# A change to a kernel

A Trainium2 kernel in raw Bass. Each change is traced through the code before it is run; then its result is given, and at the end why.

## The inputs

From the reference program:

~~~python
kernel_name = 'mk_lm_tower_d1_tok_ids1024_r4_537f68'
~~~

The reference program's inputs, by name, type and shape:

~~~text
x: int32 [32, 128]
L0_tok_w: float32 [50257, 256]
L0_attn_w: float32 [256, 1024]
L0_attn_u: float32 [256, 1024]
L0_attn_bias: float32 [1024]
L0_ffn_input_patterns: float32 [2048, 256]
L0_ffn_process_input_weights: float32 [1024, 2048]
L0_ffn_process_values: float32 [1024, 128]
L0_ffn_output_input_weights: float32 [2048, 128]
L0_ffn_output_patterns: float32 [2048, 256]
~~~

## The kernel

This version passes the check below. Parts that the changes do not touch are left out, as marked.

~~~python
from contextlib import ExitStack
import concourse.bass as bass
from concourse import mybir
F32 = mybir.dt.float32
F32R = mybir.dt.float32r
F16 = mybir.dt.float16
BF16 = mybir.dt.bfloat16
I32 = mybir.dt.int32
I16 = mybir.dt.int16
U16 = mybir.dt.uint16
U32 = mybir.dt.uint32
ALU = mybir.AluOpType
ACT = mybir.ActivationFunctionType
AX_X = mybir.AxisListType.X
P = 128
EPS = 1e-5
def lm_tower(nc, x, tok_w, attn_w, attn_u, attn_bias, in_pat, proc_in_w, proc_val, out_in_w, out_pat, out):
    T, B = x.shape
    D = tok_w.shape[1]
    G4 = attn_w.shape[1]
    H = G4 // 4
    NI, NP = in_pat.shape[0], proc_in_w.shape[0]
    DV = proc_val.shape[1]
    NO = out_in_w.shape[0]
    K_IN, K_PROC, K_OUT = max(NI // 8, 64), max(NP // 8, 32), max(NO // 8, 64)
    KC = D // P
    NCH = NI // P
    PAIRS = T // 2
    Q = P // T
    NQ, PQ, OQ = NI // Q, NP // Q, NO // Q
    PT = NP // P
    GRP = NCH // 2
    STEP_GRP = GRP // 2
    FB = 4
    UPPER, LOWER = 7, 8
    ROUNDS = 1 + UPPER + LOWER + 1
    STAGED = 8
    EARLY = 6
    assert B == P and H == D and KC == 2 and Q == 4 and NCH == PAIRS == 16 and PT == 8
    ctx = ExitStack()
    with ctx:
        def sb(name, shape, dt=F32, stack=ctx):
            return stack.enter_context(nc.sbuf_tensor(name, shape, dt))
        def sem(name):
            return ctx.enter_context(nc.semaphore(name))
        hx = sb("hx", [P, T, D])
        proc_wT = sb("proc_wT", [P, NCH, NP])
        sums = sb("sums", [P, 4, Q, T])
        ident = sb("ident", [P, P])
        same_row = sb("same_row", [P, P])
        same_row16 = sb("same_row16", [P, P], F16)
        same_rowr = sb("same_rowr", [P, T], F32R)
# ... lines 53 to 102 left out
        pat_nat = proc_wT[:, 8:12, :].rearrange("p a (b d) -> p (a b) d", d=D)
        with ExitStack() as late:
            opat = sb("opat", [P, NO // P, D], F32, late)
            pval = sb("pval", [P, PT, DV + 1], F32, late)
            out_w_nat = sb("out_w_nat", [P, NO // P, DV], F32, late)
            out_wT = sb("out_wT", [P, NO], F32, late)
            vals = sb("vals", [P, NQ], F32, late)
# ... lines 110 to 117 left out
            eq = sb("eq", [P, NQ], F16, late)
            cum = sb("cum", [P, NQ], F16, late)
            rank = sb("rank", [P, NQ], F16, late)
            ge_w = sb("ge_w", [P, NQ], F32, late)
            masked = sb("masked", [P, NQ], F32, late)
            expd = sb("expd", [P, PQ], F32, late)
            selT = sb("selT", [P, NQ], F32, late)
# ... lines 125 to 132 left out
            thr = sb("thr", [P, 1], F32, late)
            lim = sb("lim", [P, 1], F32, late)
# ... lines 135 to 137 left out
            rmax_all = sb("rmax_all", [1, P], F32, late)
            nmax = sb("nmax", [P, 1], F32, late)
            preload = sb("preload", [P, 1], F32, late)
            part = sb("part", [P, DV + 1], F32, late)
            rden = sb("rden", [P, T], F32, late)
            aggT = sb("aggT", [P, T], F32, late)
            res_hi = sb("res_hi", [P, D], F32R, late)
            res_lo = sb("res_lo", [P, D], F32R, late)
        bank = [ctx.enter_context(nc.psum_tensor(f"bank{n}", [P, 512], F32)) for n in range(8)]
# ... lines 147 to 151 left out
        idx_in, w_in, u_in, bias_in, pat_in, piw_in, tail_in = map(
            sem, ["idx_in", "w_in", "u_in", "bias_in", "pat_in", "piw_in", "tail_in"])
        gathered = [sem(f"gathered{t}") for t in range(EARLY)]
        gathered_rest = sem("gathered_rest")
        zeroed_c, stats_seen = sem("zeroed_c"), sem("stats_seen")
        nexted, chose = map(sem, ["nexted", "chose"])
        built, ones_in = map(sem, ["built", "ones_in"])
        zeroed, consts, idx_cast, idx_T, idx_done = map(sem, ["zeroed", "consts", "idx_cast", "idx_T", "idx_done"])
        w_split, u_split, w_added, w_summed, w_shifted = map(
            sem, ["w_split", "u_split", "w_added", "w_summed", "w_shifted"])
        w_his, u_his = map(sem, ["w_his", "u_his"])
        patT_done, patT_his, patT_los = map(sem, ["patT_done", "patT_his", "patT_los"])
        gates_if, gates_og = map(sem, ["gates_if", "gates_og"])
# ... lines 165 to 174 left out
        pe_tail, act_tail, dve_tail = map(sem, ["pe_tail", "act_tail", "dve_tail"])
        counted, totaled, stepped = map(sem, ["counted", "totaled", "stepped"])
        canded, counted_act = map(sem, ["canded", "counted_act"])
        row_ps, row_added, stored = map(sem, ["row_ps", "row_added", "stored"])
        block = ctx.enter_context(nc.Block())
        def flat(ap):
            return ap.rearrange("p a b -> p (a b)")
        @block.sync
        def _(sp):
            sp.dma_start(idx_rows[:], x).then_inc(idx_in, 16)
            sp.dma_start(bias_nat[:], attn_bias.rearrange("(a n) -> a n", a=1)).then_inc(bias_in, 16)
            sp.dma_start(w_nat, attn_w.rearrange("(k p) n -> p k n", p=P)).then_inc(w_in, 16)
            sp.wait_ge(gathered[0], 16)
            sp.wait_ge(gathered[1], 16)
            sp.dma_start(u_nat, attn_u.rearrange("(k p) n -> p k n", p=P)).then_inc(u_in, 16)
            sp.dma_start(pat_nat, in_pat.rearrange("(c p) d -> p c d", p=P)).then_inc(pat_in, 16)
            def load_piw(i):
                sp.dma_start(proc_wT[:, i, :].rearrange("p (a n) -> p a n", a=PT),
                             proc_in_w[:, i * P:(i + 1) * P].rearrange("(a p) n -> p a n", p=P)).then_inc(piw_in, 16)
            for i in range(STAGED):
                load_piw(i)
            sp.wait_ge(patT_los, GRP)
            for i in range(STAGED, NCH):
                load_piw(i)
            sp.wait_ge(gates_og, T)
            sp.dma_start(pval[:, :, 0:DV], proc_val.rearrange("(c p) d -> p c d", p=P)).then_inc(tail_in, 16)
            sp.dma_start(out_w_nat[:], out_in_w.rearrange("(c p) d -> p c d", p=P)).then_inc(tail_in, 16)
            sp.dma_start(opat[:], out_pat.rearrange("(c p) d -> p c d", p=P)).then_inc(tail_in, 16)
            for n in range(T // 4):
                sp.wait_ge(row_added, 2 * (n + 1))
                sp.dma_start(out[4 * n:4 * n + 4].rearrange("t b d -> b t d"), hx[:, 4 * n:4 * n + 4, :]
                             ).then_inc(stored, 16)
            sp.wait_ge(stored, 16 * (T // 4))
        @block.gpsimd
        def _(pool):
            pool.memset(ident[:], 0.0).then_inc(zeroed, 1)
            pool.memset(minus_half[:], -0.5).then_inc(consts, 1)
            pool.memset(minus_ones[:], -1.0).then_inc(consts, 1)
            pool.wait_ge(zeroed, 1)
            pool.affine_select(out=ident[:], in_=ident[:], compare_op=ALU.not_equal, fill=1.0, base=0,
                               pattern=[[-1, P]], channel_multiplier=1).then_inc(consts, 1)
            pool.memset(ones[:], 1.0).then_inc(consts, 1)
            pool.wait_ge(idx_done, 1)
            def pow_rstd(n):
                pool.wait_ge(eps_done, n + 1)
                pool.tensor_tensor(rstd[:], var_eps[:], minus_half[:], ALU.pow).then_inc(rstd_done, 1)
            due = {4: 0, 5: 1, 12: 2, 22: 3, 31: 4}
            for t in range(T):
                if t in due:
                    pow_rstd(due[t])
                pool.indirect_dma_start(hx[:, t, :], None, tok_w, bass.IndirectOffsetOnAxis(ap=idx[:, t:t + 1], axis=0)
                                        ).then_inc(gathered[t] if t < EARLY else gathered_rest, 16)
            with pool.Fori(len(due), T + 2) as n:
                pow_rstd(n)
            pool.wait_ge(gates_og, T)
            pool.memset(pval[:, :, DV:DV + 1], 1.0).then_inc(ones_in, 1)
            n = 0
            def build(ins, then=False):
                nonlocal n
                ins.then_inc(built, 1)
                n += 1
                if then:
                    pool.wait_ge(built, n)
            build(pool.memset(same_row[:], 0.0))
            build(pool.memset(minus_before[:], 0.0), then=True)
            for d in range(-(Q - 1), Q):
                build(pool.affine_select(out=same_row[:], in_=same_row[:], compare_op=ALU.not_equal, fill=1.0,
                                         base=T * d, pattern=[[-1, P]], channel_multiplier=1), then=True)
            for d in range(1, Q):
                build(pool.affine_select(out=minus_before[:], in_=minus_before[:], compare_op=ALU.not_equal, fill=-1.0,
                                         base=T * d, pattern=[[-1, P]], channel_multiplier=1), then=True)
            build(pool.tensor_copy(same_row16[:], same_row[:]))
            build(pool.tensor_copy(minus_before16[:], minus_before[:]))
            build(pool.tensor_scalar(minus_half_row16[:], same_row[:], -0.5, None, ALU.mult))
            build(pool.tensor_scalar(half_row16[:], same_row[:], 0.5, None, ALU.mult))
            build(pool.tensor_copy(same_rowr[:], same_row[:, 0:T]))
            for j in range(4):
                for d in range(4):
                    build(pool.memset(digit_tab[:, LOWER, j, d:d + 1], float((4 * d + j) * 4 ** (LOWER - 1))))
            pool.wait_ge(built, n)
            for m in range(LOWER - 1, -1, -1):
                build(pool.tensor_scalar(flat(digit_tab[:, m, 0:4, :]), flat(digit_tab[:, m + 1, 0:4, :]), 0.25, None,
                                         ALU.mult), then=True)
            build(pool.tensor_scalar(digit_tab[:, :, 4, :], digit_tab[:, :, 3, :], -0.5, None, ALU.add))
            build(pool.memset(neg_cand[:], -16384.5))
            build(pool.memset(cnt[:, 0:1], 1024.0))
            for j, N in enumerate((NQ, PQ)):
                build(pool.memset(half_n[:, j:j + 1], N / 2))
            for j, (N, k) in enumerate(((NI, K_IN), (NP, K_PROC), (NO, K_OUT))):
                build(pool.memset(lim_n[:, j:j + 1], (k - N / 2) / Q))
                build(pool.memset(k_of[:, j, 0:2], float(k)))
                build(pool.memset(k_of[:, j, 2:3], float(N - k + 1)))
        BUILT = 2 + (2 * Q - 1) + (Q - 1) + 5 + 16 + LOWER + 1 + 2 + 2 + 9
        @block.tensor
        def _(pe):
            def tr(o, i):
                return pe.transpose(o, i, ident[:])
            def x_transposes(t):
                pe.wait_ge(xn_done, t + 1)
                if not (isinstance(t, int) and t == 0):
                    pe.wait_ge(xT_los, t)
                for k in range(KC):
                    last = tr(xT_ps[:, k, :], xn[:, k * P:(k + 1) * P])
                last.then_inc(xT_done, 1)
            def x_products(t, alone=False):
                pe.wait_ge(xT_his, t + 1)
                pe.wait_ge(xT_los, t + 1)
# ... lines 282 to 293 left out
            def h_transposes(t):
                pe.wait_ge(h_done, t + 1)
                for k in range(KC):
                    last = tr(hT_ps[:, k, :], h2[:, k * P:(k + 1) * P])
                last.then_inc(hT_done, 1)
            def h_products(t):
                pe.wait_ge(hT_his, t)
                for half in range(2):
                    cols = slice(half * 512, half * 512 + 512)
                    for n, (a, b) in enumerate(((hT_hi, u_hi), (hT_hi, u_lo), (hT_lo, u_hi))):
                        if half == 0 and n == 2:
                            pe.wait_ge(hT_los, t)
                        for k in range(KC):
                            last = pe.matmul(gates[half][:], a[:, k, :], b[:, k, cols], start=False,
                                             stop=n == 2 and k == KC - 1)
                    last.then_inc((gates_if, gates_og)[half], 1)
            def y_transposes(i):
                pe.wait_ge(yn_done, i * 2)
                for s in range(2):
                    for k in range(KC):
                        last = tr(yT_ps[:, k, s, :], yn[:, s, k * P:(k + 1) * P])
                last.then_inc(yT_done, 1)
# ... lines 316 to 329 left out
            def pattern_transposes(g):
                if g >= FB:
                    pe.wait_ge(patT_los, g - FB + 1)
                for c in range(2):
                    for k in range(KC):
                        last = tr(ffn_ps[g % FB][:, (c * 2 + k) * P:(c * 2 + k + 1) * P],
                                  pat_nat[:, 2 * g + c, k * P:(k + 1) * P])
                last.then_inc(patT_done, 1)
# ... lines 338 to 388 left out
            pe_n = [0]
            def told(ins):
                pe_n[0] += 1
                ins.then_inc(pe_tail, 1)
            def values_back(src, chunks):
                for g in range(chunks):
                    last = tr(bank[5][:, g * P:(g + 1) * P], src[:, g * P:(g + 1) * P])
                told(last)
            def search(n, between=()):
                tot = bank[6]
                def total(cols, *terms):
                    for m, (weights, c) in enumerate(terms):
                        last = pe.matmul(tot[:, cols], weights, c, start=m == 0, stop=m == len(terms) - 1)
                    return last
                half = (same_row16[:], half_n[:, n % 2:n % 2 + 1])
                between = list(between)
                for r in range(ROUNDS):
                    pe.wait_ge(counted, ROUNDS * n + r + 1)
                    if r == 0:
                        total(slice(0, 2), (same_row16[:], cnt[:, 1:3]))
                        pe.wait_ge(counted_act, ROUNDS * n + r + 1)
                        last = total(slice(2, 3), half, (minus_half_row16[:], cnt_act[:]),
                                     (minus_half_row16[:], cnt[:, 1:2]), (minus_half_row16[:], cnt[:, 1:2]))
                    elif r < ROUNDS - 1:
                        total(slice(0, 3), (same_row16[:], cnt[:]))
                        pe.wait_ge(counted_act, ROUNDS * n + r + 1)
                        last = total(slice(3, 4), half, (minus_half_row16[:], cnt_act[:]))
                    else:
                        pe.wait_ge(counted_act, ROUNDS * n + r + 1)
                        last = total(slice(0, 1), (same_row16[:], lim_n[:, n:n + 1]), (half_row16[:], cnt_act[:]),
                                     (half_row16[:], cnt_tie[:]), (minus_before16[:], cnt_tie[:]))
                    last.then_inc(totaled, 1)
                    if between and r < ROUNDS - 1:
                        between.pop(0)()
                assert not between
# ... lines 424 to 429 left out
            def piw_transposes(i):
                def run():
                    if i == 0:
                        pe.wait_ge(piw_in, 16 * NCH)
                    if i >= 2:
                        pe.wait_ge(qT_kept, i - 1)
                    for a in range(PT):
                        last = tr(bank[2 * (i % 2) + a // 4][:, a % 4 * P:(a % 4 + 1) * P],
                                  proc_wT[:, i, a * P:(a + 1) * P])
                    last.then_inc(qT_done, 1)
                return run
            def out_w_transposes(b):
                def run():
                    if b == 0:
                        pe.wait_ge(tail_in, 48)
                        pe.wait_ge(qT_kept, NCH)
                    for a in range(4):
                        last = tr(bank[b][:, a * P:(a + 1) * P], out_w_nat[:, 4 * b + a, :])
                    if b == 3:
                        told(last)
                return run
            search(0, [piw_transposes(i) for i in range(NCH)])
            pe.wait_ge(dve_tail, 2)
            values_back(masked, 4)
            pe.wait_ge(dve_tail, 3)
            pe.wait_ge(qT_kept, NCH)
            for n in range(NCH):
                c, g = n // 4, n % 4
                for j in range(Q):
                    last = pe.matmul(bank[7][T * j:T * (j + 1), 0:PQ], selT[:, g * P + c * T:g * P + (c + 1) * T],
                                     proc_wT[:, n, j * PQ:(j + 1) * PQ], start=n == 0, stop=n == NCH - 1,
                                     tile_position=(0, T * j))
            told(last)
            def rmax_transpose():
                pe.wait_ge(dve_tail, 4)
                told(pe.transpose(bank[4][0:1, 0:P], rmax[:], ident[:]))
            def rmax_spread():
                pe.wait_ge(dve_tail, 5)
                told(pe.matmul(bank[4][:, 256:257], rmax_all[0:1, :], ident[0:1, 0:1], start=True, stop=True))
            search(1, [lambda: None, rmax_transpose, lambda: None, lambda: None, rmax_spread]
                   + [out_w_transposes(b) for b in range(4)])
            pe.wait_ge(dve_tail, 7)
            values_back(masked, 2)
            pe.wait_ge(dve_tail, 8)
            pe.wait_ge(ones_in, 1)
            for h in range(2):
                for c in range(Q):
                    last = pe.matmul(bank[7][T * c:T * (c + 1), 0:DV + 1], selT[:, h * P + c * T:h * P + (c + 1) * T],
                                     pval[:, 2 * c + h, :], start=h == 0, stop=h == 1, tile_position=(0, T * c))
            told(last)
            pe.wait_ge(dve_tail, 9)
            pe.matmul(bank[4][:, 0:T], part[:, 0:DV], same_row[:, 0:T], start=True, stop=True)
            told(pe.matmul(bank[4][:, 64:64 + T], part[:, DV:DV + 1].to_broadcast([P, P]), same_row[:, 0:T],
                           start=True, stop=True))
            pe.wait_ge(dve_tail, 10)
            for j in range(Q):
                last = pe.matmul(bank[7][T * j:T * (j + 1), :], aggT[:], out_wT[:, j * OQ:(j + 1) * OQ],
                                 start=True, stop=True, tile_position=(0, T * j))
            told(last)
            search(2)
            pe.wait_ge(dve_tail, 11)
            values_back(masked, 4)
            pe.wait_ge(dve_tail, 12)
            for g in range(4):
                for c in range(Q):
                    last = pe.matmul(bank[7][T * c:T * (c + 1), 0:D], selT[:, g * P + c * T:g * P + (c + 1) * T],
                                     opat[:, 4 * c + g, :], start=g == 0, stop=g == 3, tile_position=(0, T * c))
            told(last)
            pe.wait_ge(dve_tail, 13)
            for n in range(T // 2):
                if n >= 4:
                    pe.wait_ge(row_added, n - 3)
                for r in range(2):
                    row = same_rowr[:, 2 * n + r:2 * n + r + 1].to_broadcast([P, P])
                    pe.matmul(bank[n % 4][:, r * D:(r + 1) * D], row, res_hi[:], start=True, stop=False)
                    last = pe.matmul(bank[n % 4][:, r * D:(r + 1) * D], row, res_lo[:], start=False, stop=True)
                last.then_inc(row_ps, 1)
        @block.scalar
        def _(act):
            def copy(o, i):
                return act.activation(o, i, ACT.Copy)
            def gate_tanhs(t):
                act.wait_ge(gates_if, t + 1)
                act.activation(t_if[:], gates[0][:], ACT.Tanh, scale=0.5).then_inc(tanh_if, 1)
                act.wait_ge(gates_og, t + 1)
                act.activation(t_g[:], gates[1][:, H:2 * H], ACT.Tanh).then_inc(tanh_g, 1)
                act.activation(t_o[:], gates[1][:, 0:H], ACT.Tanh, scale=0.5).then_inc(tanh_o, 1)
            def x_hi(t):
                act.wait_ge(xT_done, t + 1)
                act.activation(flat(xT_hi[:]), flat(xT_ps), ACT.Copy, bias=1.0).then_inc(xT_his, 1)
            def gelu(i, g, free):
                n = (i - 1) * GRP + g
                act.wait_ge(ffn_done, n + 1)
                if free:
                    act.wait_ge(summed, n - FB + 1)
                act.activation(gelu_out[:, g % FB].rearrange("p a b -> p (a b)"), ffn_ps[g % FB][:],
                               ACT.Gelu).then_inc(gelu_done, 1)
            def y_hi(i):
                act.wait_ge(yT_done, i)
                copy(yT_hi[:].rearrange("p k s b -> p (k s b)"), yT_ps.rearrange("p k s b -> p (k s b)")
                     ).then_inc(yT_his, 1)
# ... lines 531 to 552 left out
                act.wait_ge(w_shifted, half + 1)
                copy(w_hi[:, :, half * 512:half * 512 + 512], w_nat[:, :, half * 512:half * 512 + 512]
                     ).then_inc(w_his, 1)
            x_hi(0)
            act.wait_ge(u_in, 16)
            act.activation(flat(u_hi[:]), flat(u_nat), ACT.Copy, scale=0.5).then_inc(u_his, 1)
            for s in range(2):
                step(0, s, "first")
# ... lines 561 to 570 left out
            def counts(n, N, between=lambda r: None):
                for r in range(ROUNDS):
                    act.wait_ge(canded, ROUNDS * n + r + 1)
                    if r == ROUNDS - 1:
                        values, bias = vals, thr[:]
                    else:
                        values = v_top[:].bitcast(I16) if r == 0 else w_top if r <= UPPER else w_low
                        bias = neg_cand[:] if r == 0 else cand[:, 4:5]
                    act.activation(act_met[:, 0:N], values[:, 0:N], ACT.Sign, scale=-1.0, bias=bias,
                                   accum_out=cnt_act[:]).then_inc(counted_act, 1)
                    if r < ROUNDS - 1:
                        between(r)
            def keep_piw(i):
                act.wait_ge(qT_done, i + 1)
                for h in range(2):
                    last = copy(proc_wT[:, i, h * 512:(h + 1) * 512], bank[2 * (i % 2) + h][:])
                last.then_inc(qT_kept, 1)
            with nc.allow_low_precision(reason="whole numbers up to 512 are exact in float16"):
                act.wait_ge(built, BUILT)
                counts(0, NQ, lambda r: keep_piw(r - 1) if r else None)
                for i in range(ROUNDS - 2, NCH):
                    keep_piw(i)
                act.wait_ge(pe_tail, 3)
                act.wait_ge(dve_tail, 2)
                act.activation(vals[:, 0:PQ], bank[7][:, 0:PQ], ACT.Gelu).then_inc(act_tail, 1)
                def between(r):
                    if r == 6:
                        act.wait_ge(dve_tail, 6)
                        act.activation(expd[:], vals[:, 0:PQ], ACT.Exp, bias=nmax[:]).then_inc(act_tail, 1)
                    if r == 9:
                        act.activation(preload[:], nmax[:], ACT.Gelu)
                    if r == 10:
                        act.wait_ge(pe_tail, 6)
                    if 10 <= r < 14:
                        last = copy(out_wT[:, (r - 10) * 512:(r - 9) * 512], bank[r - 10][:])
                        if r == 13:
                            last.then_inc(act_tail, 1)
                counts(1, PQ, between)
                act.wait_ge(pe_tail, 10)
                act.wait_ge(dve_tail, 7)
                act.activation(vals[:], bank[7][:], ACT.Gelu).then_inc(act_tail, 1)
                counts(2, NQ)
        @block.vector
        def _(dve):
# ... lines 615 to 621 left out
            own = [0]
            def own_step(ins):
                own[0] += 1
                ins.then_inc(stepped, 1)
                dve.wait_ge(stepped, own[0])
            def norm(n, h_of=None, x_of=None):
                parts = [(0, h_of)] if h_of is not None else []
                parts += [(1, x_of)] if x_of is not None else []
                for j, t in parts:
                    last = dve.bn_stats(stats[:, j, :], hx[:, bass.ds(t, 1), :].rearrange("p a d -> p (a d)"))
                last.then_inc(stat_done, 1)
                dve.wait_ge(stat_done, n + 1)
                dve.sem_inc(stats_seen, 1)
                for j, t in parts:
                    last = dve.bn_aggr(mean_var[:, j, :], stats[:, j, :])
                last.then_inc(aggr_done, 1)
                dve.wait_ge(aggr_done, n + 1)
                a, b = parts[0][0], parts[-1][0] + 1
                dve.tensor_scalar(var_eps[:, a:b], mean_var[:, a:b, 1], EPS, None, ALU.add).then_inc(eps_done, 1)
            def norm_end(n, h_of=None, x_of=None, s=0):
                dve.wait_ge(rstd_done, n + 1)
                if h_of is not None:
                    dve.tensor_scalar(yn[:, s, :], hx[:, bass.ds(h_of, 1), :].rearrange("p a d -> p (a d)"),
                                      mean_var[:, 0, 0:1], rstd[:, 0:1], ALU.subtract, ALU.mult).then_inc(yn_done, 1)
                if x_of is not None:
                    if not (isinstance(x_of, int) and x_of == 0):
                        dve.wait_ge(xT_done, x_of)
                    dve.tensor_scalar(xn[:], hx[:, bass.ds(x_of, 1), :].rearrange("p a d -> p (a d)"),
                                      mean_var[:, 1, 0:1], rstd[:, 1:2], ALU.subtract, ALU.mult).then_inc(xn_done, 1)
            def x_lo(t):
                dve.wait_ge(xT_his, t + 1)
                dve.scalar_tensor_tensor(out=flat(xT_lo[:]), in0=flat(xT_ps), scalar=1.0,
                                         in1=flat(xT_hi[:]).bitcast(F32), op0=ALU.add, op1=ALU.subtract
                                         ).then_inc(xT_los, 1)
            def sum_gelu(i, g):
                dve.wait_ge(gelu_done, (i - 1) * GRP + g + 1)
                c, g0 = (2 * g) // 4, (2 * g) % 4
                dve.tensor_reduce(sums[:, g0:g0 + 2, c, bass.ds((i - 1) * 2, 2)],
                                  gelu_out[:, g % FB].rearrange("p (c s) b -> p c s b", c=2), AX_X, ALU.add
                                  ).then_inc(summed, 1)
            def y_lo(i):
                dve.wait_ge(yT_his, i)
                dve.tensor_tensor(yT_lo[:].rearrange("p k s b -> p (k s b)"), yT_ps.rearrange("p k s b -> p (k s b)"),
                                  yT_hi[:].rearrange("p k s b -> p (k s b)").bitcast(F32), ALU.subtract
                                  ).then_inc(yT_los, 1)
# ... lines 667 to 720 left out
            def shift_w(half):
                dve.wait_ge(w_summed, half + 1)
                w_cols = w_nat[:, :, half * 512:half * 512 + 512]
                dve.scalar_tensor_tensor(out=w_cols, in0=gates[half][:].unsqueeze(1).to_broadcast([P, KC, 512]),
                                         scalar=-1.0 / D, in1=w_cols, op0=ALU.mult, op1=ALU.add
                                         ).then_inc(w_shifted, 1)
            def w_lo_half(half):
                dve.wait_ge(w_his, half + 1)
                cols = slice(half * 512, half * 512 + 512)
                dve.tensor_tensor(w_lo[:, :, cols], w_nat[:, :, cols], w_hi[:, :, cols].bitcast(F32), ALU.subtract
                                  ).then_inc(w_split, 1)
# ... lines 732 to 735 left out
            dve.wait_ge(gathered[0], 16)
            norm(0, x_of=0)
            shift_w(0)
            shift_w(1)
            norm_end(0, x_of=0)
            w_lo_half(0)
            w_lo_half(1)
            x_lo(0)
            dve.wait_ge(gathered[1], 16)
            norm(1, x_of=1)
            norm_end(1, x_of=1)
            dve.wait_ge(u_his, 1)
            dve.scalar_tensor_tensor(out=flat(u_lo[:]), in0=flat(u_nat), scalar=0.5, in1=flat(u_hi[:]).bitcast(F32),
                                     op0=ALU.mult, op1=ALU.subtract).then_inc(u_split, 1)
            for s in range(2):
                step(0, s, "first")
# ... lines 752 to 759 left out
            y_lo(PAIRS)
            for g in range(GRP):
                sum_gelu(PAIRS, g)
            def select_top(n, v, total, k, weigh, between=lambda r: None):
                rev = total - k + 1
                N = v.shape[1]
                done = ROUNDS * n
                halves = v.bitcast(U16).rearrange("p (n t) -> p n t", t=2)
                v_top16, w_top16, w_low16 = v_top[:, 0:N], w_top[:, 0:N], w_low[:, 0:N]
                def next_round(ins, r):
                    ins.then_inc(canded, 1)
                    dve.wait_ge(canded, done + r + 1)
                def count(r, values, a, b):
                    dve.tensor_scalar(met1[:, 0:N], values, a, None, ALU.is_ge, ALU.add, accum_out=cnt[:, 1:2])
                    dve.tensor_scalar(met2[:, 0:N], values, b, None, ALU.is_ge, ALU.add, accum_out=cnt[:, 2:3]
                                      ).then_inc(counted, 1)
# ... lines 776 to 815 left out
                dve.tensor_scalar(eq[:, 0:N], v, thr[:], None, ALU.is_equal, ALU.add, accum_out=cnt_tie[:]
                                  ).then_inc(counted, 1)
                dve.wait_ge(counted, done + ROUNDS)
                dve.tensor_tensor_scan(cum[:, 0:N], eq[:, 0:N], eq[:, 0:N], 0.0, ALU.add, ALU.bypass
                                       ).then_inc(stepped, 1)
                own[0] += 1
                dve.scalar_tensor_tensor(out=ge_w[:, 0:N], in0=v, scalar=thr[:], in1=weigh,
                                         op0=ALU.is_ge, op1=ALU.mult)
                dve.wait_ge(stepped, own[0])
                own_step(dve.tensor_tensor(rank[:, 0:N], cum[:, 0:N], eq[:, 0:N], ALU.mult))
                dve.wait_ge(totaled, done + ROUNDS)
                own_step(dve.tensor_scalar(lim[:], bank[6][:, 0:1], 0.0, None, ALU.max))
                dve.scalar_tensor_tensor(out=masked[:, 0:N], in0=rank[:, 0:N], scalar=lim[:],
                                         in1=ge_w[:, 0:N], op0=ALU.is_le, op1=ALU.mult).then_inc(dve_tail, 1)
            dve.wait_ge(pe_tail, 1)
            own_step(dve.tensor_scalar(vals[:], bank[4][:], 1.0 / B, None, ALU.mult))
            dve.sem_inc(dve_tail, 1)
            dve.wait_ge(built, BUILT)
            with nc.allow_low_precision(reason="whole numbers up to 512 are exact in float16"):
                select_top(0, vals[:], NI, K_IN, vals[:])
            dve.wait_ge(pe_tail, 2)
            dve.tensor_copy(selT[:], bank[5][:]).then_inc(dve_tail, 1)
            dve.wait_ge(act_tail, 1)
            v2 = vals[:, 0:PQ]
            def row_max(r):
                if r == 1:
                    dve.tensor_reduce(rmax[:], v2, AX_X, ALU.max).then_inc(dve_tail, 1)
                if r == 3:
                    dve.wait_ge(pe_tail, 4)
                    own_step(dve.tensor_copy(rmax_row[:], bank[4][0:1, 0:P]))
                    own_step(dve.tensor_reduce(rmax_t[:], rmax_row[0:1, :].rearrange("p (c t) -> p t c", c=Q),
                                               AX_X, ALU.max))
                if r == 4:
                    dve.tensor_copy(rmax_all[:].rearrange("p (c t) -> p c t", c=Q),
                                    rmax_t[:].unsqueeze(1).to_broadcast([1, Q, T])).then_inc(dve_tail, 1)
                if r == 6:
                    dve.wait_ge(pe_tail, 5)
                    dve.tensor_scalar(nmax[:], bank[4][:, 256:257], -1.0, None, ALU.mult).then_inc(dve_tail, 1)
                if r == ROUNDS - 2:
                    dve.wait_ge(act_tail, 2)
            with nc.allow_low_precision(reason="whole numbers up to 512 are exact in float16"):
                select_top(1, v2, NP, K_PROC, expd[:], row_max)
            dve.wait_ge(pe_tail, 7)
            dve.tensor_copy(selT[:, 0:2 * P], bank[5][:, 0:2 * P]).then_inc(dve_tail, 1)
            dve.wait_ge(pe_tail, 8)
            dve.tensor_copy(part[:], bank[7][:, 0:DV + 1]).then_inc(dve_tail, 1)
            dve.wait_ge(pe_tail, 9)
            own_step(dve.reciprocal(rden[:], bank[4][:, 64:64 + T]))
            dve.wait_ge(act_tail, 3)
            dve.tensor_tensor(aggT[:], bank[4][:, 0:T], rden[:], ALU.mult).then_inc(dve_tail, 1)
            dve.wait_ge(act_tail, 4)
            with nc.allow_low_precision(reason="whole numbers up to 512 are exact in float16"):
                select_top(2, vals[:], NO, K_OUT, vals[:])
            dve.wait_ge(pe_tail, 11)
            dve.tensor_copy(selT[:], bank[5][:]).then_inc(dve_tail, 1)
            dve.wait_ge(pe_tail, 12)
            own_step(dve.tensor_copy(res_hi[:], bank[7][:, 0:D]))
            dve.tensor_tensor(res_lo[:], bank[7][:, 0:D], res_hi[:].bitcast(F32), ALU.subtract
                              ).then_inc(dve_tail, 1)
            for n in range(T // 2):
                dve.wait_ge(row_ps, n + 1)
                rows = hx[:, 2 * n:2 * n + 2, :].rearrange("p t d -> p (t d)")
                dve.tensor_tensor(rows, rows, bank[n % 4][:], ALU.add).then_inc(row_added, 1)
_INS = ["x", "L0_tok_w", "L0_attn_w", "L0_attn_u", "L0_attn_bias", "L0_ffn_input_patterns",
        "L0_ffn_process_input_weights", "L0_ffn_process_values", "L0_ffn_output_input_weights",
        "L0_ffn_output_patterns"]
_OUT = ((32, 128, 256), "float32")
def kernel(**inputs):
# ... lines 884 to 889 left out
    for name in _INS:
        a = _np.ascontiguousarray(inputs[name])
        arrays[f"in_{name}_dram"] = a
        args.append(nc.dram_tensor(f"in_{name}_dram", a.shape, _mybir.dt.from_np(a.dtype), kind="ExternalInput").ap())
    shape, dtype = _OUT
    args.append(nc.dram_tensor("out_dram", shape, _mybir.dt.from_np(_np.dtype(dtype)), kind="ExternalOutput").ap())
# ... lines 896 to 899 left out
~~~

## The check

Each version is built for the chip and then run in the instruction-level simulator with its race detector on. The run must end, and the outputs must be finite and agree with the reference within bounds. A version can fail by a data race, a semaphore race, a deadlock, NaN or inf, wrong values, a read of memory that it has not written, or a refusal by the build. The simulator fills memory that was never written with NaN and refuses most reads of bytes that still belong to an earlier tile. The race detector takes semaphore waits and drains, with what follows from them, as order. Queue order serves between TensorE's matmuls and transposes, except in the row-tile case below; on another engine it does not order a compute instruction's write after an earlier compute instruction's read, whatever the distance. It also counts as data races, when nothing orders them, two engines on one PSUM bank and 32-partition quadrant, reads included; two matmuls from different row tiles of one tiling mode into one bank and quadrant; and two Pool instructions in which different Q7 cores both read or both write the same 16 partitions, the cores being counted from each operand's start partition. A wait on an engine's compute instruction covers its earlier compute instructions. Most reads of SBUF or PSUM bytes last written under another tensor's name are refused, padding included.

## Change 1, to the kernel above

~~~diff
--- before.py
+++ after.py
@@ -103,7 +103,7 @@
         pat_nat = proc_wT[:, 8:12, :].rearrange("p a (b d) -> p (a b) d", d=D)
         with ExitStack() as late:
             opat = sb("opat", [P, NO // P, D], F32, late)
-            pval = sb("pval", [P, PT, DV + 1], F32, late)
+            pval = sb("pval", [P, PT, DV], F32, late)
             out_w_nat = sb("out_w_nat", [P, NO // P, DV], F32, late)
             out_wT = sb("out_wT", [P, NO], F32, late)
             vals = sb("vals", [P, NQ], F32, late)
@@ -118,6 +118,7 @@
             eq = sb("eq", [P, NQ], F16, late)
             cum = sb("cum", [P, NQ], F16, late)
             rank = sb("rank", [P, NQ], F16, late)
+            ge = sb("ge", [P, NQ], F32, late)
             ge_w = sb("ge_w", [P, NQ], F32, late)
             masked = sb("masked", [P, NQ], F32, late)
             expd = sb("expd", [P, PQ], F32, late)
@@ -138,8 +139,8 @@
             rmax_all = sb("rmax_all", [1, P], F32, late)
             nmax = sb("nmax", [P, 1], F32, late)
             preload = sb("preload", [P, 1], F32, late)
-            part = sb("part", [P, DV + 1], F32, late)
-            rden = sb("rden", [P, T], F32, late)
+            row_sum = sb("row_sum", [P, 1], F32, late)
+            rden = sb("rden", [P, 1], F32, late)
             aggT = sb("aggT", [P, T], F32, late)
             res_hi = sb("res_hi", [P, D], F32R, late)
             res_lo = sb("res_lo", [P, D], F32R, late)
@@ -155,7 +156,8 @@
         gathered_rest = sem("gathered_rest")
         zeroed_c, stats_seen = sem("zeroed_c"), sem("stats_seen")
         nexted, chose = map(sem, ["nexted", "chose"])
-        built, ones_in = map(sem, ["built", "ones_in"])
+        built, ge_done, den_done, rden_done = map(sem, ["built", "ge_done", "den_done", "rden_done"])
+        back_T, back_in, ge_seen = map(sem, ["back_T", "back_in", "ge_seen"])
         zeroed, consts, idx_cast, idx_T, idx_done = map(sem, ["zeroed", "consts", "idx_cast", "idx_T", "idx_done"])
         w_split, u_split, w_added, w_summed, w_shifted = map(
             sem, ["w_split", "u_split", "w_added", "w_summed", "w_shifted"])
@@ -197,14 +199,14 @@
             for i in range(STAGED, NCH):
                 load_piw(i)
             sp.wait_ge(gates_og, T)
-            sp.dma_start(pval[:, :, 0:DV], proc_val.rearrange("(c p) d -> p c d", p=P)).then_inc(tail_in, 16)
+            sp.dma_start(pval[:], proc_val.rearrange("(c p) d -> p c d", p=P)).then_inc(tail_in, 16)
             sp.dma_start(out_w_nat[:], out_in_w.rearrange("(c p) d -> p c d", p=P)).then_inc(tail_in, 16)
             sp.dma_start(opat[:], out_pat.rearrange("(c p) d -> p c d", p=P)).then_inc(tail_in, 16)
-            for n in range(T // 4):
-                sp.wait_ge(row_added, 2 * (n + 1))
-                sp.dma_start(out[4 * n:4 * n + 4].rearrange("t b d -> b t d"), hx[:, 4 * n:4 * n + 4, :]
-                             ).then_inc(stored, 16)
-            sp.wait_ge(stored, 16 * (T // 4))
+            pieces = [(0, 2), (2, 4)] + [(t, t + 4) for t in range(4, T, 4)]
+            for a, b in pieces:
+                sp.wait_ge(row_added, b // 2)
+                sp.dma_start(out[a:b].rearrange("t b d -> b t d"), hx[:, a:b, :]).then_inc(stored, 16)
+            sp.wait_ge(stored, 16 * len(pieces))
         @block.gpsimd
         def _(pool):
             pool.memset(ident[:], 0.0).then_inc(zeroed, 1)
@@ -218,7 +220,7 @@
             def pow_rstd(n):
                 pool.wait_ge(eps_done, n + 1)
                 pool.tensor_tensor(rstd[:], var_eps[:], minus_half[:], ALU.pow).then_inc(rstd_done, 1)
-            due = {4: 0, 5: 1, 12: 2, 22: 3, 31: 4}
+            due = {4: 0, 5: 1, 12: 2, 20: 3, 29: 4}
             for t in range(T):
                 if t in due:
                     pow_rstd(due[t])
@@ -226,8 +228,6 @@
                                         ).then_inc(gathered[t] if t < EARLY else gathered_rest, 16)
             with pool.Fori(len(due), T + 2) as n:
                 pow_rstd(n)
-            pool.wait_ge(gates_og, T)
-            pool.memset(pval[:, :, DV:DV + 1], 1.0).then_inc(ones_in, 1)
             n = 0
             def build(ins, then=False):
                 nonlocal n
@@ -264,6 +264,11 @@
                 build(pool.memset(lim_n[:, j:j + 1], (k - N / 2) / Q))
                 build(pool.memset(k_of[:, j, 0:2], float(k)))
                 build(pool.memset(k_of[:, j, 2:3], float(N - k + 1)))
+            for n, (N, weigh) in enumerate(((NQ, vals), (PQ, expd), (NQ, vals))):
+                pool.wait_ge(canded, ROUNDS * (n + 1))
+                pool.tensor_scalar(ge[:, 0:N], vals[:, 0:N], thr[:], None, ALU.is_ge).then_inc(ge_seen, 1)
+                pool.wait_ge(ge_seen, n + 1)
+                pool.tensor_tensor(ge_w[:, 0:N], ge[:, 0:N], weigh[:, 0:N], ALU.mult).then_inc(ge_done, 1)
         BUILT = 2 + (2 * Q - 1) + (Q - 1) + 5 + 16 + LOWER + 1 + 2 + 2 + 9
         @block.tensor
         def _(pe):
@@ -390,10 +395,11 @@
             def told(ins):
                 pe_n[0] += 1
                 ins.then_inc(pe_tail, 1)
-            def values_back(src, chunks):
+            def values_back(first, chunks):
                 for g in range(chunks):
-                    last = tr(bank[5][:, g * P:(g + 1) * P], src[:, g * P:(g + 1) * P])
-                told(last)
+                    if g >= 2:
+                        pe.wait_ge(back_in, first + g - 1)
+                    tr(bank[5 - g % 2][:, 0:P], masked[:, g * P:(g + 1) * P]).then_inc(back_T, 1)
             def search(n, between=()):
                 tot = bank[6]
                 def total(cols, *terms):
@@ -450,59 +456,59 @@
                 return run
             search(0, [piw_transposes(i) for i in range(NCH)])
             pe.wait_ge(dve_tail, 2)
-            values_back(masked, 4)
-            pe.wait_ge(dve_tail, 3)
+            values_back(0, 4)
             pe.wait_ge(qT_kept, NCH)
             for n in range(NCH):
-                c, g = n // 4, n % 4
+                g, c = n // 4, n % 4
+                if c == 0:
+                    pe.wait_ge(back_in, g + 1)
                 for j in range(Q):
                     last = pe.matmul(bank[7][T * j:T * (j + 1), 0:PQ], selT[:, g * P + c * T:g * P + (c + 1) * T],
-                                     proc_wT[:, n, j * PQ:(j + 1) * PQ], start=n == 0, stop=n == NCH - 1,
+                                     proc_wT[:, 4 * c + g, j * PQ:(j + 1) * PQ], start=n == 0, stop=n == NCH - 1,
                                      tile_position=(0, T * j))
             told(last)
             def rmax_transpose():
-                pe.wait_ge(dve_tail, 4)
+                pe.wait_ge(dve_tail, 3)
                 told(pe.transpose(bank[4][0:1, 0:P], rmax[:], ident[:]))
             def rmax_spread():
-                pe.wait_ge(dve_tail, 5)
+                pe.wait_ge(dve_tail, 4)
                 told(pe.matmul(bank[4][:, 256:257], rmax_all[0:1, :], ident[0:1, 0:1], start=True, stop=True))
             search(1, [lambda: None, rmax_transpose, lambda: None, lambda: None, rmax_spread]
                    + [out_w_transposes(b) for b in range(4)])
+            pe.wait_ge(dve_tail, 6)
+            values_back(4, 2)
+            pe.matmul(bank[6][:, 0:1], same_row[:], row_sum[:], start=True, stop=True).then_inc(den_done, 1)
+            pe.wait_ge(tail_in, 48)
+            for h in range(2):
+                pe.wait_ge(back_in, 4 + h + 1)
+                for c in range(Q):
+                    last = pe.matmul(bank[7][:, 0:T], pval[:, 2 * c + h, :], selT[:, h * P + c * T:h * P + (c + 1) * T],
+                                     start=h == 0 and c == 0, stop=h == 1 and c == Q - 1)
+            told(last)
             pe.wait_ge(dve_tail, 7)
-            values_back(masked, 2)
-            pe.wait_ge(dve_tail, 8)
-            pe.wait_ge(ones_in, 1)
-            for h in range(2):
-                for c in range(Q):
-                    last = pe.matmul(bank[7][T * c:T * (c + 1), 0:DV + 1], selT[:, h * P + c * T:h * P + (c + 1) * T],
-                                     pval[:, 2 * c + h, :], start=h == 0, stop=h == 1, tile_position=(0, T * c))
-            told(last)
-            pe.wait_ge(dve_tail, 9)
-            pe.matmul(bank[4][:, 0:T], part[:, 0:DV], same_row[:, 0:T], start=True, stop=True)
-            told(pe.matmul(bank[4][:, 64:64 + T], part[:, DV:DV + 1].to_broadcast([P, P]), same_row[:, 0:T],
-                           start=True, stop=True))
-            pe.wait_ge(dve_tail, 10)
             for j in range(Q):
                 last = pe.matmul(bank[7][T * j:T * (j + 1), :], aggT[:], out_wT[:, j * OQ:(j + 1) * OQ],
                                  start=True, stop=True, tile_position=(0, T * j))
             told(last)
             search(2)
-            pe.wait_ge(dve_tail, 11)
-            values_back(masked, 4)
-            pe.wait_ge(dve_tail, 12)
+            pe.wait_ge(dve_tail, 8)
+            values_back(6, 4)
             for g in range(4):
+                pe.wait_ge(back_in, 6 + g + 1)
                 for c in range(Q):
                     last = pe.matmul(bank[7][T * c:T * (c + 1), 0:D], selT[:, g * P + c * T:g * P + (c + 1) * T],
                                      opat[:, 4 * c + g, :], start=g == 0, stop=g == 3, tile_position=(0, T * c))
             told(last)
-            pe.wait_ge(dve_tail, 13)
+            pe.wait_ge(dve_tail, 9)
             for n in range(T // 2):
                 if n >= 4:
                     pe.wait_ge(row_added, n - 3)
+                rows = [same_rowr[:, 2 * n + r:2 * n + r + 1].to_broadcast([P, P]) for r in range(2)]
                 for r in range(2):
-                    row = same_rowr[:, 2 * n + r:2 * n + r + 1].to_broadcast([P, P])
-                    pe.matmul(bank[n % 4][:, r * D:(r + 1) * D], row, res_hi[:], start=True, stop=False)
-                    last = pe.matmul(bank[n % 4][:, r * D:(r + 1) * D], row, res_lo[:], start=False, stop=True)
+                    pe.matmul(bank[n % 4][:, r * D:(r + 1) * D], rows[r], res_hi[:], start=True, stop=False)
+                    if n == 0 and r == 0:
+                        pe.wait_ge(dve_tail, 10)
+                    last = pe.matmul(bank[n % 4][:, r * D:(r + 1) * D], rows[r], res_lo[:], start=False, stop=True)
                 last.then_inc(row_ps, 1)
         @block.scalar
         def _(act):
@@ -553,7 +559,8 @@
                 act.wait_ge(w_shifted, half + 1)
                 copy(w_hi[:, :, half * 512:half * 512 + 512], w_nat[:, :, half * 512:half * 512 + 512]
                      ).then_inc(w_his, 1)
-            x_hi(0)
+                if half == 0:
+                    x_hi(0)
             act.wait_ge(u_in, 16)
             act.activation(flat(u_hi[:]), flat(u_nat), ACT.Copy, scale=0.5).then_inc(u_his, 1)
             for s in range(2):
@@ -590,25 +597,25 @@
                 counts(0, NQ, lambda r: keep_piw(r - 1) if r else None)
                 for i in range(ROUNDS - 2, NCH):
                     keep_piw(i)
-                act.wait_ge(pe_tail, 3)
+                act.wait_ge(pe_tail, 2)
                 act.wait_ge(dve_tail, 2)
                 act.activation(vals[:, 0:PQ], bank[7][:, 0:PQ], ACT.Gelu).then_inc(act_tail, 1)
                 def between(r):
                     if r == 6:
-                        act.wait_ge(dve_tail, 6)
+                        act.wait_ge(dve_tail, 5)
                         act.activation(expd[:], vals[:, 0:PQ], ACT.Exp, bias=nmax[:]).then_inc(act_tail, 1)
                     if r == 9:
                         act.activation(preload[:], nmax[:], ACT.Gelu)
                     if r == 10:
-                        act.wait_ge(pe_tail, 6)
+                        act.wait_ge(pe_tail, 5)
                     if 10 <= r < 14:
                         last = copy(out_wT[:, (r - 10) * 512:(r - 9) * 512], bank[r - 10][:])
                         if r == 13:
                             last.then_inc(act_tail, 1)
                 counts(1, PQ, between)
-                act.wait_ge(pe_tail, 10)
-                act.wait_ge(dve_tail, 7)
-                act.activation(vals[:], bank[7][:], ACT.Gelu).then_inc(act_tail, 1)
+                act.wait_ge(rden_done, 1)
+                act.wait_ge(pe_tail, 7)
+                act.activation(vals[:], bank[7][:], ACT.Gelu, scale=rden[:]).then_inc(act_tail, 1)
                 counts(2, NQ)
         @block.vector
         def _(dve):
@@ -736,11 +743,11 @@
             dve.wait_ge(gathered[0], 16)
             norm(0, x_of=0)
             shift_w(0)
+            norm_end(0, x_of=0)
             shift_w(1)
-            norm_end(0, x_of=0)
             w_lo_half(0)
+            x_lo(0)
             w_lo_half(1)
-            x_lo(0)
             dve.wait_ge(gathered[1], 16)
             norm(1, x_of=1)
             norm_end(1, x_of=1)
@@ -760,7 +767,7 @@
             y_lo(PAIRS)
             for g in range(GRP):
                 sum_gelu(PAIRS, g)
-            def select_top(n, v, total, k, weigh, between=lambda r: None):
+            def select_top(n, v, total, k, between=lambda r: None):
                 rev = total - k + 1
                 N = v.shape[1]
                 done = ROUNDS * n
@@ -819,29 +826,32 @@
                 dve.tensor_tensor_scan(cum[:, 0:N], eq[:, 0:N], eq[:, 0:N], 0.0, ALU.add, ALU.bypass
                                        ).then_inc(stepped, 1)
                 own[0] += 1
-                dve.scalar_tensor_tensor(out=ge_w[:, 0:N], in0=v, scalar=thr[:], in1=weigh,
-                                         op0=ALU.is_ge, op1=ALU.mult)
+                dve.wait_ge(totaled, done + ROUNDS)
+                dve.tensor_scalar(lim[:], bank[6][:, 0:1], 0.0, None, ALU.max)
                 dve.wait_ge(stepped, own[0])
                 own_step(dve.tensor_tensor(rank[:, 0:N], cum[:, 0:N], eq[:, 0:N], ALU.mult))
-                dve.wait_ge(totaled, done + ROUNDS)
-                own_step(dve.tensor_scalar(lim[:], bank[6][:, 0:1], 0.0, None, ALU.max))
-                dve.scalar_tensor_tensor(out=masked[:, 0:N], in0=rank[:, 0:N], scalar=lim[:],
-                                         in1=ge_w[:, 0:N], op0=ALU.is_le, op1=ALU.mult).then_inc(dve_tail, 1)
+                dve.wait_ge(ge_done, n + 1)
+                dve.scalar_tensor_tensor(out=masked[:, 0:N], in0=rank[:, 0:N], scalar=lim[:], in1=ge_w[:, 0:N],
+                                         op0=ALU.is_le, op1=ALU.mult, **({"accum_out": row_sum[:]} if n == 1 else {})
+                                         ).then_inc(dve_tail, 1)
+            def selected(first, chunks):
+                for g in range(chunks):
+                    dve.wait_ge(back_T, first + g + 1)
+                    dve.tensor_copy(selT[:, g * P:(g + 1) * P], bank[5 - g % 2][:, 0:P]).then_inc(back_in, 1)
             dve.wait_ge(pe_tail, 1)
             own_step(dve.tensor_scalar(vals[:], bank[4][:], 1.0 / B, None, ALU.mult))
             dve.sem_inc(dve_tail, 1)
             dve.wait_ge(built, BUILT)
             with nc.allow_low_precision(reason="whole numbers up to 512 are exact in float16"):
-                select_top(0, vals[:], NI, K_IN, vals[:])
-            dve.wait_ge(pe_tail, 2)
-            dve.tensor_copy(selT[:], bank[5][:]).then_inc(dve_tail, 1)
+                select_top(0, vals[:], NI, K_IN)
+            selected(0, 4)
             dve.wait_ge(act_tail, 1)
             v2 = vals[:, 0:PQ]
             def row_max(r):
                 if r == 1:
                     dve.tensor_reduce(rmax[:], v2, AX_X, ALU.max).then_inc(dve_tail, 1)
                 if r == 3:
-                    dve.wait_ge(pe_tail, 4)
+                    dve.wait_ge(pe_tail, 3)
                     own_step(dve.tensor_copy(rmax_row[:], bank[4][0:1, 0:P]))
                     own_step(dve.tensor_reduce(rmax_t[:], rmax_row[0:1, :].rearrange("p (c t) -> p t c", c=Q),
                                                AX_X, ALU.max))
@@ -849,27 +859,25 @@
                     dve.tensor_copy(rmax_all[:].rearrange("p (c t) -> p c t", c=Q),
                                     rmax_t[:].unsqueeze(1).to_broadcast([1, Q, T])).then_inc(dve_tail, 1)
                 if r == 6:
-                    dve.wait_ge(pe_tail, 5)
+                    dve.wait_ge(pe_tail, 4)
                     dve.tensor_scalar(nmax[:], bank[4][:, 256:257], -1.0, None, ALU.mult).then_inc(dve_tail, 1)
                 if r == ROUNDS - 2:
                     dve.wait_ge(act_tail, 2)
             with nc.allow_low_precision(reason="whole numbers up to 512 are exact in float16"):
-                select_top(1, v2, NP, K_PROC, expd[:], row_max)
-            dve.wait_ge(pe_tail, 7)
-            dve.tensor_copy(selT[:, 0:2 * P], bank[5][:, 0:2 * P]).then_inc(dve_tail, 1)
-            dve.wait_ge(pe_tail, 8)
-            dve.tensor_copy(part[:], bank[7][:, 0:DV + 1]).then_inc(dve_tail, 1)
-            dve.wait_ge(pe_tail, 9)
-            own_step(dve.reciprocal(rden[:], bank[4][:, 64:64 + T]))
+                select_top(1, v2, NP, K_PROC, row_max)
+            selected(4, 2)
+            dve.wait_ge(den_done, 1)
+            dve.reciprocal(rden[:], bank[6][:, 0:1]).then_inc(rden_done, 1)
             dve.wait_ge(act_tail, 3)
-            dve.tensor_tensor(aggT[:], bank[4][:, 0:T], rden[:], ALU.mult).then_inc(dve_tail, 1)
+            dve.wait_ge(pe_tail, 6)
+            dve.tensor_copy(aggT[:], bank[7][:, 0:T]).then_inc(dve_tail, 1)
             dve.wait_ge(act_tail, 4)
             with nc.allow_low_precision(reason="whole numbers up to 512 are exact in float16"):
-                select_top(2, vals[:], NO, K_OUT, vals[:])
-            dve.wait_ge(pe_tail, 11)
-            dve.tensor_copy(selT[:], bank[5][:]).then_inc(dve_tail, 1)
-            dve.wait_ge(pe_tail, 12)
-            own_step(dve.tensor_copy(res_hi[:], bank[7][:, 0:D]))
+                select_top(2, vals[:], NO, K_OUT)
+            selected(6, 4)
+            dve.wait_ge(pe_tail, 8)
+            dve.tensor_copy(res_hi[:], bank[7][:, 0:D]).then_inc(dve_tail, 1)
+            dve.wait_ge(dve_tail, 9)
             dve.tensor_tensor(res_lo[:], bank[7][:, 0:D], res_hi[:].bitcast(F32), ALU.subtract
                               ).then_inc(dve_tail, 1)
             for n in range(T // 2):
~~~

### Trace

1. The hunks in order:
- Late tensors: `pval` loses its ones column (4128 to 4096 bytes a partition), `ge` is added (2048 bytes), and `part` gives way to `row_sum`, with `rden` now `[P, 1]`.
- Semaphores: `ones_in` goes. `ge_done`, `den_done`, `rden_done`, `back_T`, `back_in` and `ge_seen` come.
- SP: `pval` is loaded whole, and the stores go out in `pieces`.
- Pool: `due` moves to 20 and 29, the `gates_og` wait and the ones memset go, and a `ge`/`ge_w` loop follows the builds.
- PE: `values_back` goes chunk by chunk through banks 5 and 4. The process product is reordered, a denominator goes to bank 6, the value product is transposed in bank 7, and the row adds split their wait.
- ACT: `x_hi(0)` moves between the halves, the thresholds are renumbered, and Gelu gets `scale=rden[:]`.
- DVE: the startup is reordered, the select tail is rewritten, and `selected` and the normalisation are new.

2. Does any renumbered `pe_tail` wait miss? Increment 1 is left out, but `dve.wait_ge(pe_tail, 1)` shows it. Then come the process product 2, rmax transpose 3, spread 4, out_w b=3 5, value product 6, output product 7 and opat product 8. ACT waits 2, 5, 7 and DVE waits 3, 4, 6, 8, each on its own producer.

3. For `dve_tail`: `sem_inc` 1, masked(0) 2, rmax 3, rmax_all 4, nmax 5, masked(1) 6, aggT 7, masked(2) 8, res_hi 9, res_lo 10. PE waits 2, 3, 4, 6, 7, 8, 9, 10 and ACT waits 2 and 5. All match.

4. Can the chunk ring collide in a bank? With first=0, g=0 writes bank 5 and g=1 bank 4. g=2 returns to bank 5 after `back_in` 1, the copy of g=0. g=3 returns to bank 4 after `back_in` 2. DVE waits `back_T` 1, 2, 3, 4, so it reads one bank while PE writes the other. For first=4, `back_T` reaches 5 and 6. For first=6, it reaches 7 to 10, with g=2 waiting `back_in` 7 and g=3 waiting 8. There is no cycle, since chunks 0 and 1 need nothing back.

5. Bank 4 is also used for rmax. The rmax transpose waits `dve_tail` 3, which comes after `selected(0, 4)`. Chunk 1 of `values_back(4, 2)` follows `dve_tail` 6, after the nmax read. Rewriting `selT` is safe too: `back_T` 5 comes after PE's process products, and `back_T` 7 after the value products.

6. Process product: n=0 gives g=0, c=0 and reads `proc_wT` 0; n=5 gives g=1, c=1 and chunk 5; n=15 gives g=3, c=3 and chunk 15. `4 * c + g` pairs with `g * P + c * T`, the same pairing as before in another order. Start at n=0 and stop at n=15 hold for each of the four quadrants.

7. Pool's first new read is `vals` and `thr` after `canded` 17. ACT already reads `thr` in its last round at that count, so the writer is covered. `ge` is read after `ge_seen`. Could the next `ge` write pass the old read? The n=1 write waits `canded` 34, issued by DVE after `dve.wait_ge(ge_done, 1)`. `ge_w` has the same chain past the masked read. All operands are SBUF, and each core stays on its own partitions.

8. `expd` for n=1: ACT writes it between rounds 6 and 7. PE waits `counted_act` of later rounds before their totals, and DVE waits `act_tail` 2 in `row_max(ROUNDS - 2)`. `select_top` is partly left out, so where `between` is called is unseen. The last `canded` needs the thr choice, which needs round 15's total, so the exp is earlier either way.

9. Overwriting `vals`: the first Gelu waits `dve_tail` 2, and masked(0) waited `ge_done` 1. The second waits `rden_done`, after masked(1), which waited `ge_done` 2. ACT's own round-16 read is covered through `totaled` to DVE's `rden_done`.

10. DVE's select tail: `lim` is now written without its own increment. The later `own_step(rank)` waits for rank's completion, which covers `lim` before masked reads it. Scan completion is waited before rank. Bank 6 is read after `totaled`.

11. Denominator: masked(1) writes `row_sum` as its accumulator, and PE reads it after `dve_tail` 6. Bank 6 is then free, since lim was read before. `same_row[P,P]` times `[P,1]` puts the sum of the four partitions of row t on every one of them. `rden[p]` therefore matches output partition T*j+t, and scaling before Gelu equals dividing `aggT`. ScalarE accepts a `[P,1]` scale pointer. An accumulator on `scalar_tensor_tensor` is taken to be a sum; the Trainium skill does not say for this instruction.

12. Value product: `pval[:, 2c+h, :]` transposed times a `[128, 32]` slice gives `[DV, T]`, summed over eight matmuls with one start and one stop. That is what part and same_row gave together. Bank 7 is read by DVE at `pe_tail` 6 and rewritten after `dve_tail` 7. `out_wT` is covered by DVE's `act_tail` 3 wait ahead of that.

13. Removing Pool's `gates_og` wait: the loop runs pow up to n=33, needing `eps_done` 34. With two opening norms and one per step, the 34th norm reads the hidden state of step 31, which comes after the last gates. `step` is partly left out, but the counts fit this, so the builds still follow the gates. Nothing else needs the ones column.

14. `due`: pow 3 before gather 20 and pow 4 before gather 29 need x rows 3 and 4 and h rows 1 and 2. Those rows are under `EARLY` = 6 and already issued, so no cycle arises.

15. Startup: `xn_done` now precedes `shift_w(1)`. ACT's `x_hi(0)` waits `xT_done` 1 before w_hi half 1, and PE reaches the transposes after both sums. Would half 1 of the sums need ACT? The visible ACT loop tail only waits `w_shifted`. `x_lo(0)` now precedes `w_lo_half(1)`, so `x_products` must rely on `w_split`, not on `xT_los`. The wait stands in left-out lines; `w_split` has an increment per half. `shift_w(1)` still precedes `xT_los` 1. The next mean_var write follows the wait on `xT_his`, covering the xn read.

16. Layout: `out_w_nat` moves down 32 bytes, and tensors behind `ge` move up 2016. If small Pool-built tables lie in the late region, they could now land on a buffer the last feed-forward still uses. Their declarations are left out, so this stays open. Growth is about 1.5 KB, and the total cannot be formed.

17. End: `res_lo` waits `dve_tail` 9. In the first row add, PE takes res_hi at 9 and res_lo at 10, in bank 0, while DVE reads bank 7. Stores need `row_added` 1, 2, 4, ..., 16. Nine pieces give 144 for the last wait, and rows still being added are disjoint.

18. Weighing: no printed line yields a fault. The riskiest new access is Pool's `ge_w` write beside DVE's masked read, closed by `canded` 34 after the `ge_done` wait. What remains is unseen: the `w_split` wait and the late layout. The forecast is a pass.

Verdict before the run: it passes the check (chance of passing: 77 in 100).

### Result

The version passed the check.

## Why change 1 passed

A near version failed with a data race:

~~~text
PsumBankConflict: PSUM bank conflict (core 0): DVE READ(bank5) and the earlier PE WRITE(bank5) both use PSUM bank 5, partitions 0-31, and nothing orders them: the earlier instruction is PE instruction #2709 and engine DVE is only synchronized with PE instructions through #2706.
Prior Instruction I-1371 :  PE Matmult out=[dt.float32@bank5_set+384:[[512, 128], [1, 128]]] in=[dt.float32@ident_set:[[128, 128], [1, 128]], dt.float32@masked_set+384:[[512, 128], [1, 128]]] start_tensor_calc=True stop_tensor_calc=True is_transpose=True tile_size=(128, 128) tile_position=(0, 0)  update:S[back_T]++1
[cut]
~~~

From that version to this one:

~~~diff
--- before.py
+++ after.py
@@ -396,7 +396,9 @@
                 pe_n[0] += 1
                 ins.then_inc(pe_tail, 1)
-            def values_back(chunks):
+            def values_back(first, chunks):
                 for g in range(chunks):
-                    tr(bank[5][:, g * P:(g + 1) * P], masked[:, g * P:(g + 1) * P]).then_inc(back_T, 1)
+                    if g >= 2:
+                        pe.wait_ge(back_in, first + g - 1)
+                    tr(bank[5 - g % 2][:, 0:P], masked[:, g * P:(g + 1) * P]).then_inc(back_T, 1)
             def search(n, between=()):
                 tot = bank[6]
@@ -455,5 +457,5 @@
             search(0, [piw_transposes(i) for i in range(NCH)])
             pe.wait_ge(dve_tail, 2)
-            values_back(4)
+            values_back(0, 4)
             pe.wait_ge(qT_kept, NCH)
             for n in range(NCH):
@@ -475,6 +477,6 @@
                    + [out_w_transposes(b) for b in range(4)])
             pe.wait_ge(dve_tail, 6)
-            values_back(2)
-            pe.matmul(bank[4][:, 0:1], same_row[:], row_sum[:], start=True, stop=True).then_inc(den_done, 1)
+            values_back(4, 2)
+            pe.matmul(bank[6][:, 0:1], same_row[:], row_sum[:], start=True, stop=True).then_inc(den_done, 1)
             pe.wait_ge(tail_in, 48)
             for h in range(2):
@@ -491,5 +493,5 @@
             search(2)
             pe.wait_ge(dve_tail, 8)
-            values_back(4)
+            values_back(6, 4)
             for g in range(4):
                 pe.wait_ge(back_in, 6 + g + 1)
@@ -836,5 +838,5 @@
                 for g in range(chunks):
                     dve.wait_ge(back_T, first + g + 1)
-                    dve.tensor_copy(selT[:, g * P:(g + 1) * P], bank[5][:, g * P:(g + 1) * P]).then_inc(back_in, 1)
+                    dve.tensor_copy(selT[:, g * P:(g + 1) * P], bank[5 - g % 2][:, 0:P]).then_inc(back_in, 1)
             dve.wait_ge(pe_tail, 1)
             own_step(dve.tensor_scalar(vals[:], bank[4][:], 1.0 / B, None, ALU.mult))
@@ -866,5 +868,5 @@
             selected(4, 2)
             dve.wait_ge(den_done, 1)
-            dve.reciprocal(rden[:], bank[4][:, 0:1]).then_inc(rden_done, 1)
+            dve.reciprocal(rden[:], bank[6][:, 0:1]).then_inc(rden_done, 1)
             dve.wait_ge(act_tail, 3)
             dve.wait_ge(pe_tail, 6)
~~~

The rule, from the check's text and the PSUM skill page, is that two engines on one bank and 32-partition quadrant need an order between them, even at disjoint columns. Chunk-by-chunk return makes this tight, because DVE copies one chunk while PE transposes the next.

In the near version every chunk went to `bank[5][:, g * P:(g + 1) * P]` with no wait in `values_back`. The message shows the g=3 transpose (`bank5_set+384`, PE #2709) against a DVE read of bank 5 with DVE synchronized only through #2706. Three transposes apart, that read is likely the copy of chunk 0.

Here `bank[5 - g % 2][:, 0:P]` puts neighbouring chunks in banks 5 and 4. `pe.wait_ge(back_in, first + g - 1)` holds g=2 until chunk 0 is copied, and g=3 until chunk 1 is. With first=0 those waits are 1 and 2, and with first=6 they are 7 and 8.

Bank 4 now carries chunk 1, so a denominator left there could meet DVE's copy of that chunk (not run). It moved to `bank[6][:, 0:1]`. DVE's `lim` read of bank 6 precedes `dve_tail` 6, and PE's next write there follows `dve_tail` 7, issued after the reciprocal.

On a chip. No chip run of this version is shown, and a pass in the simulator leaves that open.

The trace in hindsight. The forecast was right. Step 4 decided it: the two-bank ring and the `back_in` waits, recounted 1, 2 and 7, 8, leave no bank shared without order. Steps 5 and 11 closed the other uses of banks 4 and 6.

Step 16 is false in "Growth is about 1.5 KB": 2048 - 32 - 512 - 124 gives 1380 bytes before padding. Its shift of 2016 bytes likewise holds only up to `row_sum`: `rden` and the tensors declared after it move up less, because `part` and `rden` shrank.

Step 15 rested on left-out lines for PE's order of sums and transposes and for the `w_split` wait. Steps 8, 13 and 16 leaned partly on such lines, and step 11 guessed that the accumulator is a sum. The pass settles these doubts for the simulator only.

To carry over. When a whole-bank copy between TensorE and VectorE is split into chunks with a semaphore each, check the bank of every chunk still being read against every later TensorE write, disjoint columns included. Then recheck whatever else used the bank added to the ring.
